# A change to a kernel

A Trainium2 kernel in raw Bass. Each change is traced through the code before it is run; then its result is given, and at the end why.

## The inputs

From the reference program:

~~~python
kernel_name = 'mk_adaln_ffn_d1_seqx_r4_a2b83c'
_drawn_inputs = setup_inputs
def setup_inputs(seed: int=0):
    np.random.seed(seed)
    _w = jnp.asarray
    def _rec_inputs():
        import jax
        import jax.numpy as jnp
        _rk = jax.random.key(seed)
        x = -7.109e-05 + 0.9999 * jax.random.normal(jax.random.fold_in(_rk, 1), (32, 64, 512), jnp.float32)
        _lenS = 64 - jax.random.randint(jax.random.fold_in(_rk, 7), (32,), 0, max(1, 64 // 4) + 1, jnp.int32)
        _lenS2 = 64 - jax.random.randint(jax.random.fold_in(_rk, 8), (32,), 0, max(1, 64 // 4) + 1, jnp.int32)
        itok_B_1_198 = jax.random.randint(jax.random.fold_in(_rk, 11), (32,), 1, 199, jnp.int32)
        return (x, itok_B_1_198)
    x, itok_B_1_198 = _rec_inputs()
    def _L0_cond_setup():
        import jax, jax.numpy as jnp
        import numpy as np
        B, C, T = (128, 64, 512)
        S, D = (200, 64)
        key = jax.random.key(seed)
        k1, k2, k3 = jax.random.split(key, 3)
        x = jax.random.normal(k1, (B, C, T), dtype=jnp.float32)
        conditions = jax.random.randint(k2, (B,), 0, S, dtype=jnp.int64)
        weights = jax.random.normal(k3, (S, C, D), dtype=jnp.float32) / jnp.sqrt(jnp.float32(C))
        return {'x': x, 'conditions': conditions, 'weights': weights}
    _L0_cond_all = _L0_cond_setup()
    _L0_cond_in = {k: v for k, v in _L0_cond_all.items() if k in ('weights',)}
    del _L0_cond_all
    def _L0_ffn_setup():
        import jax, jax.numpy as jnp
        import numpy as np
        E = 8
        CAPACITY_FACTOR = 1.25
        B, T, H, I = (4, 256, 512, 352)
        key = jax.random.key(seed)
        k0, k1, k2, k3, k4 = jax.random.split(key, 5)
        x = jax.random.normal(k0, (B, T, H), jnp.float32)
        Wr = jax.random.normal(k1, (E, H), jnp.float32) * 0.02
        Wg = jax.random.normal(k2, (E, I, H), jnp.float32) * 0.02
        Wu = jax.random.normal(k3, (E, I, H), jnp.float32) * 0.02
        Wd = jax.random.normal(k4, (E, H, I), jnp.float32) * 0.02
        return {'x': x, 'Wr': Wr, 'Wg': Wg, 'Wu': Wu, 'Wd': Wd}
    _L0_ffn_all = _L0_ffn_setup()
    _L0_ffn_in = {k: v for k, v in _L0_ffn_all.items() if k in ('Wr', 'Wg', 'Wu', 'Wd')}
    del _L0_ffn_all
    return {'x': x, 'itok_B_1_198': itok_B_1_198, 'L0_cond_weights': _L0_cond_in['weights'], 'L0_ffn_Wr': _L0_ffn_in['Wr'], 'L0_ffn_Wg': _L0_ffn_in['Wg'], 'L0_ffn_Wu': _L0_ffn_in['Wu'], 'L0_ffn_Wd': _L0_ffn_in['Wd']}
def setup_inputs(seed=0):
    import zlib
    import numpy as np
    out = dict(_drawn_inputs(seed))
    spreads = {}
    factors = {'L0_cond_weights': 4.589,
     'L0_ffn_Wr': 5.386,
     'L0_ffn_Wg': 4.656,
     'L0_ffn_Wu': 4.544,
     'L0_ffn_Wd': 4.542}
    for name, (base, spread) in spreads.items():
        noise = np.random.default_rng([zlib.crc32(name.encode()), seed]).standard_normal(out[name].shape)
        drawn = base * np.exp(spread * noise) if base else spread * noise
        out[name] = jnp.asarray(drawn.astype(out[name].dtype))
    for name, factor in factors.items():
        out[name] = (out[name] * factor).astype(out[name].dtype)
    return out
~~~

## The kernel

This version passes the check below. Parts that the changes do not touch are left out, as marked.

~~~python
from contextlib import ExitStack
import concourse.bass as bass
from concourse import mybir
B, C, D, H = 32, 64, 64, 512
N = B * D
S = 200
E, I = 8, 352
# ... lines 8 to 14 stand in the diff
IP = KI * P
IR = I - (KI - 1) * P
TPE = CAP // P
NT = E * TPE
A = TOP * TT
CQ = P // B
CP = C // CQ
FAR = 100000
UNIT = [(k * 2 * I, (k + 1) * 2 * I) for k in range(KH)] + [(KH * 2 * I, KH * 2 * I + KI * H)]
NU = len(UNIT)
# ... lines 25 to 41 stand in the diff
AHEAD = TPE
# ... lines 43 to 48 stand in the diff
ALU = mybir.AluOpType
# ... lines 50 to 56 stand in the diff
        def sb(name, shape, dt=F32):
# ... lines 58 to 75 stand in the diff
        row_i = sb("row_i", [P, 1], I32)
        part_i = sb("part_i", [P, 1], I32)
# ... lines 78 to 95 stand in the diff
        more = sb("more", [1, E], U16)
        rk = sb("rk", [P, E, A])
        warm = rk[:, :, :].rearrange("p e a -> p (e a)").bitcast(BF16)
        r1 = sb("r1", [P, A])
        over = sb("over", [P, A])
# ... lines 101 to 110 stand in the diff
        src_row = sb("src_row", [P, NT], U32)
        dst_row = sb("dst_row", [P, NT], U32)
        raw = sb("raw", [P, WC])
        whi = sb("whi", [P, 2, WC], F32R)
        wlo = sb("wlo", [P, 2, WC], F32R)
        xhi = sb("xhi", [P, 3, H], F32R)
        xlo = sb("xlo", [P, 3, H], F32R)
        g_sb = sb("g_sb", [P, I])
        h_sb = sb("h_sb", [P, IP])
# ... lines 120 to 139 stand in the diff
        warm_clear = sem("warm_clear")
        cond_in = sem("cond_in")
        wr_in = sem("wr_in")
        x_in = [sem(f"x_in{m}") for m in range(NM)]
# ... lines 144 to 163 stand in the diff
        oh_ok = sem("oh_ok")
        rank_ps = sem("rank_ps")
        more_ok = sem("more_ok")
        slot_ok = sem("slot_ok")
        what_ok = sem("what_ok")
# ... lines 169 to 177 stand in the diff
        raw_in = [sem(f"raw_in{u}") for u in range(NU)]
        whi_ok = sem("whi_ok")
        wlo0_ok = sem("wlo0_ok")
        wlo_ok = sem("wlo_ok")
        xg_in = [sem(f"xg_in{t}") for t in range(TPE)]
# ... lines 183 to 191 left out
        hlo_ok = sem("hlo_ok")
        y_ps = sem("y_ps")
        y_ok = sem("y_ok")
        y_out = [sem(f"y_out{t}") for t in range(TPE)]
        block = ctx.enter_context(nc.Block())
# ... lines 197 to 205 stand in the diff
            return tile(i, s) if isinstance(i, int) else FIRST
        def expert(i, s):
            return i * (PASS // TPE) + s // TPE
        def half_of(s):
            return (s // TPE) % 2
        def gate_up_banks(i, s):
            return bank[3:5] if known(i, s) == 1 else bank[5:7]
        def x_buffer(s):
            return 2 if s % TPE == TPE - 1 else s % TPE % 2
        def passed_over(eng, i, s, full, short):
            more_there = eng.value_load(more[0:1, bass.ds(expert(i, s), 1)])
# ... lines 217 to 236 left out
        def tile_before(eng, i, s, do):
            if s % TPE == 0:
# ... lines 239 to 242 left out
        def _(sp):
            def load_x(m):
                js = slice(m * 2, m * 2 + 2)
                sp.dma_start(x_sb[:, js, :], x_t[:, js, :]).then_inc(x_in[m], 16)
            sp.dma_start(condb[:, :], cond[:, :]).then_inc(cond_in, 16)
            load_x(0)
            load_x(1)
            sp.dma_start(wr_sb[:, :, :], wr[:, :, :]).then_inc(wr_in, 16)
# ... lines 251 to 264 stand in the diff
                    sp.dma_start(raw[:, a:b], wgu[bass.ds(e, 1), u * P:(u + 1) * P, :]
                                 .rearrange("o p i -> (o p) i")).then_inc(raw_in[u], 16)
                else:
                    full = (KI - 1) * P
                    sp.dma_start(raw[:, a:a + (KI - 1) * H].rearrange("p (c h) -> p c h", c=KI - 1),
                                 wd[bass.ds(e, 1), 0:full, :]
# ... lines 271 to 277 stand in the diff
            def init_out(q):
                for m in range(q * XR // 2, (q + 1) * XR // 2):
                    sp.wait_ge(x_in[m], 16)
                sp.dma_start(out_t[:, q * XR:(q + 1) * XR, :],
# ... lines 282 to 288 stand in the diff
                             xf_sb[:, bass.ds(m * 2, 2), :]).then_inc(xf_out, 16)
            for j in range(TT - 2, TT):
                sp.wait_ge(xf_ok, j + 1)
                sp.dma_start(xf_t[:, j:j + 1, :], xf_sb[:, j:j + 1, :]).then_inc(xf_out, 16)
            sp.wait_ge(xg_in[0], 16)
            for u in range(NU):
                sp.wait_ge(wlo0_ok, u + 1)
                load_unit(1, u)
            for t in range(AHEAD):
                sp.wait_ge(xg_in[t], 16)
            for q in range(EARLY_OUT, TT // XR):
                init_out(q)
            sp.dma_start(out[N:N + CAP, :].rearrange("(t p) h -> p t h", p=P),
                         x_sb[:, 0:TPE, :]).then_inc(out_init, 16)
            with sp.Fori(2, E) as e:
                for u in range(NU):
                    sp.wait_ge(wlo_ok, (e - 2) * NU + u + 1)
                    load_unit(e, u)
            for t in range(TPE):
                sp.wait_ge(y_out[t], 16 * E)
        @block.gpsimd
        def _(pool):
            nc.gpsimd.iota(row_i[:, :], [[0, 1]], base=0,
                           channel_multiplier=1).then_inc(consts, 1)
            nc.gpsimd.memset(ident[:, :], 0.0).then_inc(consts, 1)
            pool.wait_ge(consts, 2)
            nc.gpsimd.affine_select(out=ident[:, :], in_=ident[:, :], compare_op=ALU.not_equal,
                                    fill=1.0, base=0, pattern=[[-1, P]],
                                    channel_multiplier=1).then_inc(consts, 1)
            pool.wait_ge(cidx_ok, 1)
            nc.gpsimd.indirect_dma_start(
                out=wsel_sb[:, :], out_offset=None, in_=wcond[:, :],
                in_offset=bass.IndirectOffsetOnAxis(ap=cidx[:, 0:1], axis=0),
            ).then_inc(wsel_in, 16)
            nc.gpsimd.memset(upper[:, :], 1.0).then_inc(consts, 1)
            nc.gpsimd.memset(carry[:, :, :], 1.0).then_inc(consts, 1)
            pool.wait_ge(consts, IDENT + 2)
            nc.gpsimd.affine_select(out=upper[:, :], in_=upper[:, :], compare_op=ALU.is_ge,
                                    fill=0.0, base=0, pattern=[[1, P]],
                                    channel_multiplier=-1).then_inc(consts, 1)
            nc.gpsimd.memset(carry[:, :, 0:1], 0.0).then_inc(consts, 1)
# ... lines 330 to 349 stand in the diff
                if n >= TPE:
                    pool.wait_ge(y_ok, n - TPE + 1)
                nc.gpsimd.indirect_dma_start(
                    out=xg[:, n % TPE, :], out_offset=None, in_=xf_dram[:, :],
                    in_offset=bass.IndirectOffsetOnAxis(ap=src_row[:, n:n + 1], axis=0),
                ).then_inc(xg_in[n % TPE], 16)
            def scatter(n):
                if n % TPE == 0 and n > 0:
                    for q in range(TPE):
                        pool.wait_ge(y_out[q], 16 * (n // TPE))
                pool.wait_ge(y_ok, n + 1)
                nc.gpsimd.indirect_dma_start(
                    out=out[:, :], in_=y_sb[:, n % TPE, :], in_offset=None,
                    out_offset=bass.IndirectOffsetOnAxis(ap=dst_row[:, n:n + 1], axis=0),
                    compute_op=ALU.add,
                ).then_inc(y_out[n % TPE], 16)
# ... lines 366 to 368 left out
            for n in range(NT):
                if n + AHEAD < NT:
                    gather(n + AHEAD)
                if n == HELD:
                    pool.wait_ge(out_init, 16 * (TT // XR + 1))
                if n >= HELD:
                    for scattered in range(0 if n == HELD else n, n + 1):
# ... lines 376 to 406 stand in the diff
                nc.scalar.activation(xhi[:, x_buffer(s), :], ps_xT[:, :],
                                     ACT.Copy).then_inc(xhi_ok, n)
            def next_w_high(i, s):
                if 1 <= known(i, s) <= NT - TPE:
                    w_high((s - 1) % NU, ((s - 1) // NU + 1) % 2, expert(i, s - 1) + 1)
            def y_scale(i, s, n):
                act.wait_ge(y_ps, tile(i, s) + 1)
                if known(i, s) >= TPE:
                    act.wait_ge(y_out[s % TPE], expert(i, s) * 16)
                gates = xg[:, s % TPE, bass.ds(H + expert(i, s), 1)]
                nc.scalar.activation(y_sb[:, s % TPE, :], ps_y[s % 2][:, :], ACT.Copy,
                                     scale=gates).then_inc(y_ok, n)
            def step(i, s, n):
# ... lines 420 to 427 left out
                nc.scalar.activation(hhi[:, x_buffer(s), :], ps_hT[:, 0:IP],
                                     ACT.Copy).then_inc(hhi_ok, n)
                if known(i, s) > 0:
                    tile_before(act, i, s, y_scale)
            act.wait_ge(consts, IDENT)
            nc.scalar.activation(g_sb[:, 0:1], ident[:, 0:1], ACT.Silu).then_inc(silu_warm, 1)
            x_high(0, 0, 1)
            act.wait_ge(silu_warm, 1)
            act.wait_ge(more_ok, 1)
# ... lines 437 to 439 left out
        def _(dve):
            nc.vector.memset(warm[:, :], 0.0).then_inc(warm_clear, 1)
            dve.wait_ge(consts, 1)
            nc.vector.tensor_scalar(part_i[:, :], row_i[:, :], CQ - 1, None,
# ... lines 444 to 448 left out
            nc.vector.tensor_scalar(cidx[:, :], condb[:, :], float(CQ), part[:, :], ALU.mult,
                                    ALU.add).then_inc(cidx_ok, 1)
            nc.vector.memset(ohp[:, :, 0:1], 0.0).then_inc(oh_clear, 1)
            nc.vector.memset(raw[IR:P, DOWN + (KI - 1) * H:WC], 0.0).then_inc(pad_ok, 1)
            chain = [0]
            def link(ins):
# ... lines 455 to 540 stand in the diff
                                    ALU.arith_shift_right)
# ... lines 542 to 566 stand in the diff
                                           ALU.mult)
            dve.wait_ge(lists_ok, 1)
            link(nc.vector.tensor_scalar(odd[:, :], src_row[:, :], 1, C, ALU.logical_shift_right,
                                         ALU.bitwise_and))
# ... lines 571 to 582 stand in the diff
                dve.wait_ge(xhi_ok, tile(i, s) + 1)
                nc.vector.tensor_tensor(xlo[:, b, :], ps_xT[:, :], xhi[:, b, :].bitcast(F32),
                                        ALU.subtract).then_inc(xlo_ok, n)
            def next_w_low(i, s):
                if 1 <= known(i, s) <= NT - TPE:
                    a, b = UNIT[(s - 1) % NU]
                    half = ((s - 1) // NU + 1) % 2
                    dve.wait_ge(whi_ok, tile(i, s) + NU)
                    nc.vector.tensor_tensor(wlo[:, half, a:b], raw[:, a:b],
                                            whi[:, half, a:b].bitcast(F32),
                                            ALU.subtract).then_inc(wlo_ok, 1)
            def step(i, s, n):
# ... lines 595 to 597 left out
                nc.vector.tensor_tensor(h_sb[:, 0:I], g_sb[:, :], gate_up_banks(i, s)[1][:, 0:I],
                                        ALU.mult).then_inc(h_ok, n)
# ... lines 600 to 603 left out
                nc.vector.tensor_tensor(hlo[:, b, :], ps_hT[:, 0:IP], hhi[:, b, :].bitcast(F32),
                                        ALU.subtract).then_inc(hlo_ok, n)
# ... lines 606 to 609 left out
        def _(pe):
            def turned(j):
                if j in TURN_ACT:
                    pe.wait_ge(tT_act_ok, TURN_ACT.index(j) + 1)
                else:
                    pe.wait_ge(tT_dve_ok, TURN_DVE.index(j) + 1)
            def x_tile_turn(j):
                pe.wait_ge(x_in[j // 2], 16)
                if j >= XR:
                    turned(j - XR)
                for k in range(KH):
# ... lines 621 to 659 stand in the diff
                for q in (0, 1):
                    for n in (j, j + 1):
                        rows, cols = quadrants(n)[q]
                        last = nc.tensor.matmul(ps_xf[n % XR][cols, :], wq[rows, n, :],
                                                x_sb[rows, n, :], start=True, stop=True)
# ... lines 665 to 699 stand in the diff
            last.then_inc(rank_ps, 1)
            for j in range(BEFORE_RANKS, TT, 2):
                condition(j)
            pe.wait_ge(what_ok, 1)
# ... lines 704 to 719 stand in the diff
            def x_turn(i, s, n):
                pe.wait_ge(xg_in[s % TPE], (expert(i, s) + 1) * 16)
                if known(i, s) > 0:
                    pe.wait_ge(xlo_ok, tile(i, s) - n + 1)
                for k in range(KH):
                    last = nc.tensor.transpose(ps_xT[:, k * P:(k + 1) * P],
                                               xg[:, s % TPE, k * P:(k + 1) * P], ident[:, :])
                last.then_inc(xT_ps, n)
            def gate_up(i, s, n, ks):
                half, b = half_of(s), x_buffer(s)
                ps_gate, ps_up = gate_up_banks(i, s)
                for left, rights in ((xhi, (whi, wlo)), (xlo, (whi,))):
                    if 0 in ks:
                        pe.wait_ge(xhi_ok if left is xhi else xlo_ok, tile(i, s) + 1)
                    for k in ks:
                        g, u = UNIT[k][0], UNIT[k][0] + I
                        c = slice(k * P, (k + 1) * P)
                        for right in rights:
                            for ps, o in ((ps_gate, g), (ps_up, u)):
                                last = nc.tensor.matmul(
# ... lines 740 to 742 left out
                if KH - 1 in ks:
                    last.then_inc(gu_ps, n)
            def down(i, s, n, cs):
                half, b = half_of(s), x_buffer(s)
                if 0 in cs:
                    pe.wait_ge(hlo_ok, tile(i, s) + 1)
                    if known(i, s) == 0:
                        pe.wait_ge(wlo0_ok, NU)
# ... lines 751 to 754 left out
                for c in cs:
                    o = DOWN + c * H
                    for q, (left, right) in enumerate(((hhi, whi), (hhi, wlo), (hlo, whi))):
                        last = nc.tensor.matmul(ps_y[s % 2][:, :], left[:, b, c * P:(c + 1) * P],
# ... lines 759 to 761 left out
                if KI - 1 in cs:
                    last.then_inc(y_ps, n)
            def turn_h(i, s, n):
                pe.wait_ge(h_ok, tile(i, s) + 1)
                for c in range(KI):
                    last = nc.tensor.transpose(ps_hT[:, c * P:(c + 1) * P],
                                               h_sb[:, c * P:(c + 1) * P], ident[:, :])
                last.then_inc(hT_ps, n)
            def step(i, s, n):
                if known(i, s) == 0:
                    pe.wait_ge(wlo0_ok, KH)
                elif s % TPE == 0:
                    pe.wait_ge(wlo_ok, tile(i, s) - NU + 2)
# ... lines 775 to 792 left out
            pe.wait_ge(more_ok, 1)
            x_turn(0, 0, 1)
            over_slots(pe, step)
            tile_before(pe, PASSES, NT - PASS * PASSES, whole_down)
def kernel(x, itok_B_1_198, L0_cond_weights, L0_ffn_Wr, L0_ffn_Wg, L0_ffn_Wu, L0_ffn_Wd):
    import numpy as np
    import concourse.bacc as bacc
    from concourse.bass_utils import run_bass_kernel_spmd
    arrays = {
# ... lines 802 to 809 stand in the diff
    }
    arrays = {name: np.ascontiguousarray(a) for name, a in arrays.items()}
    nc = bacc.Bacc("TRN2", target_bir_lowering=False, num_devices=1)
    ins = [nc.dram_tensor(name, a.shape, mybir.dt.from_np(a.dtype), kind="ExternalInput").ap()
           for name, a in arrays.items()]
    out = nc.dram_tensor("out", (N + CAP, H), F32, kind="ExternalOutput").ap()
    build(nc, *ins, out)
    r = run_bass_kernel_spmd(nc, [arrays], core_ids=[0])
    return r.results[0]["out"][0:N].reshape(B, C, H)
~~~

## The check

Each version is built for the chip and then run in the instruction-level simulator with its race detector on. The run must end, and the outputs must be finite and agree with the reference within bounds. A version can fail by a data race, a semaphore race, a deadlock, NaN or inf, wrong values, a read of memory that it has not written, or a refusal by the build. The simulator fills memory that was never written with NaN and refuses most reads of bytes that still belong to an earlier tile. The race detector takes semaphore waits and drains, with what follows from them, as order. Queue order serves between TensorE's matmuls and transposes, except in the row-tile case below; on another engine it does not order a compute instruction's write after an earlier compute instruction's read, whatever the distance. It also counts as data races, when nothing orders them, two engines on one PSUM bank and 32-partition quadrant, reads included; two matmuls from different row tiles of one tiling mode into one bank and quadrant; and two Pool instructions in which different Q7 cores both read or both write the same 16 partitions, the cores being counted from each operand's start partition. A wait on an engine's compute instruction covers its earlier compute instructions. Most reads of SBUF or PSUM bytes last written under another tensor's name are refused, padding included.

## Change 1, to the kernel above

~~~diff
--- before.py
+++ after.py
@@ -8,7 +8,6 @@
 TOP = 2
 CAP = int(1.25 * (N * TOP / E))
 P = 128
-Q = 32
 TT = N // P
 KH = H // P
 KI = (I + P - 1) // P
@@ -25,17 +24,17 @@
 DOWN = UNIT[-1][0]
 WC = UNIT[-1][1]
 XR = 4
-GR = 4
-NG = TT // GR
 NM = TT // 2
 HALF = TT // 2
 HG = H + E
 AQ = 8
-BEFORE_RANKS = 8
+BEFORE_RANKS = 4
 EARLY_OUT = 1
 HELD = 3
+W0_EARLY = 2
+LG = ((0, 3), (3, 6), (6, NM))
 WARM_UP = 10
-KEEP_WARM = 18
+KEEP_WARM = 12
 PASS = 2 * TPE
 FIRST = TPE + 1
 PASSES = (NT - FIRST) // PASS
@@ -43,6 +42,7 @@
 F32 = mybir.dt.float32
 F32R = mybir.dt.float32r
 BF16 = mybir.dt.bfloat16
+F16 = mybir.dt.float16
 I32 = mybir.dt.int32
 U32 = mybir.dt.uint32
 U16 = mybir.dt.uint16
@@ -50,7 +50,6 @@
 ACT = mybir.ActivationFunctionType
 AX = mybir.AxisListType.X
 def build(nc, x, cond, wcond, wr, wgu, wd, out):
-    wsel_dram = nc.dram_tensor("wsel_dram", (B, C * D), F32, kind="Internal").ap()
     xf_dram = nc.dram_tensor("xf_dram", (N, HG), F32, kind="Internal").ap()
     ctx = ExitStack()
     with ctx:
@@ -58,18 +57,18 @@
             return ctx.enter_context(nc.sbuf_tensor(name, shape, dt))
         def pb(name):
             return ctx.enter_context(nc.psum_tensor(name, [P, 512], F32))
+        def pb2(name):
+            return ctx.enter_context(nc.psum_tensor(name, [P, 2, 512], F32))
         def sem(name):
             return ctx.enter_context(nc.semaphore(name))
         ident = sb("ident", [P, P])
         upper = sb("upper", [P, P], BF16)
         upper_odd = sb("upper_odd", [P, P], BF16)
-        join = sb("join", [2 * NT, NT])
         ones = sb("ones", [P, P], BF16)
         iota_e = sb("iota_e", [P, E])
-        iota_q = sb("iota_q", [P, P, AQ], BF16)
-        iota_t = sb("iota_t", [P, NT], BF16)
-        tile_of = sb("tile_of", [P, A, NT], BF16)
-        row1 = sb("row1", [P, 1])
+        iota_q = sb("iota_q", [P, P, AQ], F16)
+        iota_t = sb("iota_t", [P, NT, A], F16)
+        number = sb("number", [P, NT, A], F16)
         spare = sb("spare", [P, NT])
         carry = sb("carry", [P, E, A + 1])
         condb = sb("condb", [P, 1], I32)
@@ -78,18 +77,15 @@
         part = sb("part", [P, 1])
         cidx = sb("cidx", [P, 1], U32)
         wq = sb("wq", [P, TT, D])
-        wr_sb = sb("wr_sb", [P, KH, Q])
+        wr_sb = sb("wr_sb", [P, KH, E])
         x_sb = sb("x_sb", [P, TT, H])
-        xrT = sb("xrT", [P, NG, GR * P])
+        turned_sb = sb("turned_sb", [P, XR, KH, P])
         xr = sb("xr", [P, TT, E])
         lg = sb("lg", [P, TT, E])
-        mx = sb("mx", [P, TT])
         ex = sb("ex", [P, TT, E])
         sm = sb("sm", [P, TT])
-        gate = sb("gate", [P, TT, E])
         v8 = sb("v8", [P, TT, 8])
         i8 = sb("i8", [P, TT, 8], U32)
-        choice = sb("choice", [P, TOP, TT])
         ohp = sb("ohp", [P, E, A + 1], BF16)
         oh = ohp[:, :, 1:A + 1]
         run = sb("run", [P, E, A + 1])
@@ -101,10 +97,8 @@
         slot_f = sb("slot_f", [P, A])
         slot = sb("slot", [P, A], I32)
         slot_i = sb("slot_i", [P, 2, A], I32)
-        slot_tp = sb("slot_tp", [P, 2, A], BF16)
-        what = sb("what", [P, A, 2, NT], BF16)
-        pick_t = what[:, :, 0, :]
-        where = sb("where", [2 * NT, P])
+        slot_tp = sb("slot_tp", [P, 2, A], F16)
+        pick_t = sb("pick_t", [P, NT, A], F16)
         odd = sb("odd", [P, NT], U32)
         token = sb("token", [P, NT], U32)
         empty = sb("empty", [P, NT])
@@ -120,20 +114,23 @@
         hhi = sb("hhi", [P, 3, IP], F32R)
         hlo = sb("hlo", [P, 3, IP], F32R)
         tiles = sb("tiles", [P, TT * HG])
-        tT_sb = tiles[:, 0:TT * H].rearrange("p (g k c) -> p g k c", g=NG, k=KH)
         xf_sb = tiles[:, :].rearrange("p (j h) -> p j h", h=HG)
         xg = tiles[:, 0:TPE * HG].rearrange("p (t h) -> p t h", h=HG)
         y_sb = tiles[:, TPE * HG:TPE * (HG + H)].rearrange("p (t h) -> p t h", h=H)
-        wsel_sb = raw[:, 0:CP * D]
-        pick_p = (xrT[:, :, :].rearrange("p g c -> p (g c)").bitcast(BF16)
+        wsel_sb = tiles[:, 0:CP * D]
+        pick_p = (turned_sb[:, :, :, :].rearrange("p r k c -> p (r k c)").bitcast(F16)
                   .rearrange("p (g q a) -> p g q a", q=P, a=AQ))
-        bank = [pb(f"bank{n}") for n in range(8)]
+        low_banks = [pb(f"bank{n}") for n in range(4)]
+        ps_lg = pb2("bank4_5")
+        bank = low_banks + [ps_lg[:, 0, :], ps_lg[:, 1, :]] + [pb("bank6"), pb("bank7")]
         ps_tT = ps_xf = bank[0:XR]
-        ps_xrT, ps_xr, ps_lg = bank[5], bank[6], (bank[4], bank[7])
-        ps_rank, ps_slot, ps_total, ps_join = bank[5], bank[6], bank[7], bank[5]
+        ps_xr = bank[6:8]
+        ps_total = bank[6][:, 0:E * (A + 1)]
+        ps_slot = bank[6][:, 512 - NT:512]
+        ps_rank = bank[7][:, 0:E * A]
         ps_hT, ps_xT, ps_y = bank[7], bank[2], bank[0:2]
         consts = sem("consts")
-        CONSTS = 18
+        CONSTS = 14
         IDENT = 3
         UPPER = 6
         pad_ok = sem("pad_ok")
@@ -144,20 +141,18 @@
         part_ok = sem("part_ok")
         cidx_ok = sem("cidx_ok")
         wsel_in = sem("wsel_in")
-        wsel_out = sem("wsel_out")
-        wq_in = sem("wq_in")
+        wq_in = [sem(f"wq_in{g}") for g in range(len(LG))]
         tT_ps = sem("tT_ps")
         tT_act_ok = sem("tT_act_ok")
         tT_dve_ok = sem("tT_dve_ok")
-        xrT_ps = sem("xrT_ps")
-        xrT_ok = sem("xrT_ok")
         xr_ps = sem("xr_ps")
         xr_ok = sem("xr_ok")
         lg_ps = sem("lg_ps")
+        top_ok = sem("top_ok")
         sub_ok = sem("sub_ok")
+        gates_ok = sem("gates_ok")
         ex_ok = sem("ex_ok")
         route = sem("route")
-        gate_cols_ok = sem("gate_cols_ok")
         xf_ps = sem("xf_ps")
         xf_ok = sem("xf_ok")
         xf_out = sem("xf_out")
@@ -169,9 +164,6 @@
         pick_ok = sem("pick_ok")
         oh_clear = sem("oh_clear")
         odd_ok = sem("odd_ok")
-        choice_ok = sem("choice_ok")
-        where_ok = sem("where_ok")
-        join_ps = sem("join_ps")
         slot_ps = sem("slot_ps")
         lists_ok = sem("lists_ok")
         out_init = sem("out_init")
@@ -197,9 +189,10 @@
         x_t = x.rearrange("(j p) h -> p j h", p=P)
         xf_t = xf_dram.rearrange("(j p) h -> p j h", p=P)
         out_t = out[0:N, :].rearrange("(j p) h -> p j h", p=P)
-        wsel_t = wsel_dram.rearrange("(j t) (c d) -> (t c) j d", t=2, d=D)
-        TURN_ACT = [j for j in range(TT) if j % 2 == 0 or j == TT - 1]
-        TURN_DVE = [j for j in range(TT) if j not in TURN_ACT]
+        TURN_DVE = [1, 4, 7, 10, 13]
+        TURN_ACT = [j for j in range(TT) if j not in TURN_DVE]
+        def lg_of(j):
+            return ps_lg[:, j % 2, j // 2 * E:(j // 2 + 1) * E]
         def tile(i, s):
             return i * PASS + s
         def known(i, s):
@@ -251,14 +244,20 @@
             sp.wait_ge(x_in[0], 16)
             load_x(2)
             load_x(3)
+            sp.wait_ge(x_in[1], 16)
+            load_x(4)
+            def group_of(j):
+                return [g for g, (a, b) in enumerate(LG) if a * 2 <= j < b * 2][0]
+            def place(j):
+                sp.dma_start(wq[:, j, :], wsel_sb[j * 2 * CQ:(j + 1) * 2 * CQ, :]
+                             .rearrange("q (c d) -> q c d", d=D)).then_inc(wq_in[group_of(j)], 16)
             sp.wait_ge(wsel_in, 16)
-            for j in range(TT):
-                sp.dma_start(wq[:, j, :],
-                             wsel_sb[j * 8:(j + 1) * 8, :].rearrange("q (c d) -> q c d", d=D)).then_inc(wq_in, 16)
-            load_x(4)
-            load_x(5)
-            load_x(6)
-            load_x(7)
+            for m in range(5, NM):
+                for j in range((m - 5) * 4, (m - 4) * 4):
+                    place(j)
+                load_x(m)
+            for j in range(12, TT):
+                place(j)
             def load_unit(e, u):
                 a, b = UNIT[u]
                 if u < KH:
@@ -271,7 +270,6 @@
                                  .rearrange("o (c p) h -> p (o c) h", p=P)).then_inc(raw_in[u], 16)
                     sp.dma_start(raw[0:IR, a + (KI - 1) * H:b], wd[bass.ds(e, 1), full:I, :]
                                  .rearrange("o p h -> (o p) h")).then_inc(raw_in[u], 16)
-            sp.wait_ge(wq_in, 256)
             sp.wait_ge(pad_ok, 1)
             for u in range(NU):
                 load_unit(0, u)
@@ -282,7 +280,7 @@
                              x_sb[:, q * XR:(q + 1) * XR, :]).then_inc(out_init, 16)
             for q in range(EARLY_OUT):
                 init_out(q)
-            sp.wait_ge(gate_cols_ok, 1)
+            sp.wait_ge(gates_ok, 1)
             with sp.Fori(0, TT // 2 - 1) as m:
                 sp.wait_ge(xf_ok, m * 2 + 2)
                 sp.dma_start(xf_t[:, bass.ds(m * 2, 2), :],
@@ -330,20 +328,13 @@
             nc.gpsimd.memset(ones[:, :], 1.0).then_inc(consts, 1)
             nc.gpsimd.memset(h_sb[:, I:IP], 0.0).then_inc(consts, 1)
             for t, pattern, base, step in (
-                    (iota_e[:, :], [[1, E]], 0, 0), (row1[:, :], [[0, 1]], 1, 1),
-                    (tile_of[:, :, :], [[0, TOP], [1, TT], [0, NT]], 0, 0),
-                    (iota_t[:, :], [[1, NT]], 0, 0),
+                    (iota_e[:, :], [[1, E]], 0, 0),
+                    (number[:, :, :], [[0, NT], [0, TOP], [P, TT]], 1, 1),
+                    (iota_t[:, :, :], [[1, NT], [0, A]], 0, 0),
                     (iota_q[:, :, :], [[1, P], [0, AQ]], 0, 0),
                     (spare[:, :], [[0, E], [P, TPE]], N, 1)):
                 nc.gpsimd.iota(t, pattern, base=base, channel_multiplier=step,
                                allow_small_or_imprecise_dtypes=True).then_inc(consts, 1)
-            pool.wait_ge(consts, CONSTS - 3)
-            nc.gpsimd.memset(join[:, :], 0.0).then_inc(consts, 1)
-            for n, (fill, base) in enumerate(((1.0, 0), (float(P), -NT))):
-                pool.wait_ge(consts, CONSTS - 2 + n)
-                nc.gpsimd.affine_select(out=join[:, :], in_=join[:, :], compare_op=ALU.not_equal,
-                                        fill=fill, base=base, pattern=[[-1, NT]],
-                                        channel_multiplier=1).then_inc(consts, 1)
             pool.wait_ge(lists_ok, 1)
             pool.wait_ge(xf_out, 16 * (TT // 2 + 1))
             def gather(n):
@@ -376,31 +367,31 @@
                         scatter(scattered)
         @block.scalar
         def _(act):
-            def exps(h):
-                act.wait_ge(sub_ok, h + 1)
-                js = slice(h * HALF, (h + 1) * HALF)
-                nc.scalar.activation(ex[:, js, :], lg[:, js, :], ACT.Exp).then_inc(ex_ok, 1)
             def xf_copy(n, s):
                 act.wait_ge(xf_ps, n + 1)
                 nc.scalar.activation(xf_sb[:, bass.ds(n, 1), 0:H], ps_xf[s][:, :].unsqueeze(1),
                                      ACT.Copy).then_inc(xf_ok, 1)
             for j in TURN_ACT:
                 act.wait_ge(tT_ps, j + 1)
-                nc.scalar.activation(tT_sb[:, j // GR, :, j % GR * P:(j % GR + 1) * P],
+                if j >= XR:
+                    act.wait_ge(xr_ps, j - XR + 1)
+                nc.scalar.activation(turned_sb[:, j % XR, :, :],
                                      ps_tT[j % XR][:, :].rearrange("p (k c) -> p k c", k=KH),
                                      ACT.Copy).then_inc(tT_act_ok, 1)
-            for h in range(2):
-                exps(h)
+            def w_high(u, half, e):
+                a, b = UNIT[u]
+                act.wait_ge(raw_in[u], (e + 1) * (16 if u < KH else 32))
+                nc.scalar.activation(whi[:, half, a:b], raw[:, a:b], ACT.Copy).then_inc(whi_ok, 1)
+            for u in range(W0_EARLY):
+                w_high(u, 0, 0)
+            act.wait_ge(sub_ok, 1)
+            nc.scalar.activation(ex[:, :, :], lg[:, :, :], ACT.Exp).then_inc(ex_ok, 1)
             for n in range(XR):
                 xf_copy(n, n)
             with act.Fori(1, TT // XR) as i:
                 for s in range(XR):
                     xf_copy(i * XR + s, s)
-            def w_high(u, half, e):
-                a, b = UNIT[u]
-                act.wait_ge(raw_in[u], (e + 1) * (16 if u < KH else 32))
-                nc.scalar.activation(whi[:, half, a:b], raw[:, a:b], ACT.Copy).then_inc(whi_ok, 1)
-            for u in range(NU):
+            for u in range(W0_EARLY, NU):
                 w_high(u, 0, 0)
             def x_high(i, s, n):
                 act.wait_ge(xT_ps, tile(i, s) + 1)
@@ -455,86 +446,84 @@
                 chain[0] += 1
                 ins.then_inc(route, 1)
                 dve.wait_ge(route, chain[0])
-            def gates_first(h):
+            def turn_copy(j):
+                dve.wait_ge(tT_ps, j + 1)
+                if j >= XR:
+                    dve.wait_ge(xr_ps, j - XR + 1)
+                nc.vector.tensor_copy(
+                    turned_sb[:, j % XR, :, :],
+                    ps_tT[j % XR][:, :].rearrange("p (k c) -> p k c", k=KH)).then_inc(tT_dve_ok, 1)
+            def xr_copy(m):
+                dve.wait_ge(xr_ps, m * 2 + 2)
+                nc.vector.tensor_copy(
+                    xr[:, m * 2:m * 2 + 2, :], ps_xr[m % 2][:, 0:2 * E]
+                    .rearrange("p (j e) -> p j e", e=E)).then_inc(xr_ok, 1)
+            def top_two(g):
+                dve.wait_ge(lg_ps, g + 1)
+                tiles_of = range(LG[g][0] * 2, LG[g][1] * 2)
+                for j in tiles_of:
+                    last = nc.vector.max(v8[:, j, :], lg_of(j))
+                link(last)
+                for j in tiles_of:
+                    last = nc.vector.max_index(i8[:, j, :], v8[:, j, :], lg_of(j))
+                last.then_inc(top_ok, 1)
+                dve.wait_ge(top_ok, g + 1)
+            top = i8[:, :, 0:TOP].rearrange("p j c -> p c j")
+            def one_hot(h):
                 js = slice(h * HALF, (h + 1) * HALF)
-                wide = [P, HALF, E]
-                dve.wait_ge(lg_ps, (h + 1) * NG)
-                lg_v = ps_lg[h][:, 0:HALF * E].rearrange("p (j e) -> p j e", e=E)
-                link(nc.vector.reduce_max(mx[:, js], lg_v, AX))
-                nc.vector.tensor_tensor(lg[:, js, :], lg_v,
-                                        mx[:, js].unsqueeze(2).broadcast_to(wide),
-                                        ALU.subtract).then_inc(sub_ok, 1)
-            def gates(h):
-                js = slice(h * HALF, (h + 1) * HALF)
-                wide = [P, HALF, E]
-                dve.wait_ge(ex_ok, h + 1)
-                link(nc.vector.reduce_sum(sm[:, js], ex[:, js, :], AX))
-                link(nc.vector.reciprocal(sm[:, js], sm[:, js]))
-                link(nc.vector.tensor_tensor(gate[:, js, :], ex[:, js, :],
-                                             sm[:, js].unsqueeze(2).broadcast_to(wide), ALU.mult))
-                for j in range(h * HALF, (h + 1) * HALF):
-                    last = nc.vector.max(v8[:, j, :], gate[:, j, :])
-                link(last)
-                for j in range(h * HALF, (h + 1) * HALF):
-                    last = nc.vector.max_index(i8[:, j, :], v8[:, j, :], gate[:, j, :])
-                link(last)
-            def xrT_copy(g):
-                dve.wait_ge(xrT_ps, g + 1)
-                nc.vector.tensor_copy(xrT[:, g, :], ps_xrT[:, :]).then_inc(xrT_ok, 1)
-            def xr_sum(g):
-                dve.wait_ge(xr_ps, g + 1)
-                js = slice(g * GR, (g + 1) * GR)
-                parts = ps_xr[:, :].rearrange("p (j k c) -> p j c k", j=GR, k=KH)
-                nc.vector.reduce_sum(xr[:, js, :], parts[:, :, 0:E, :], AX).then_inc(xr_ok, 1)
-            def tT_copy(j):
-                dve.wait_ge(tT_ps, j + 1)
-                nc.vector.tensor_copy(
-                    tT_sb[:, j // GR, :, j % GR * P:(j % GR + 1) * P],
-                    ps_tT[j % XR][:, :].rearrange("p (k c) -> p k c", k=KH)).then_inc(tT_dve_ok, 1)
-            for j in TURN_DVE[0:2]:
-                tT_copy(j)
+                wide = [P, E, TOP, HALF]
+                nc.vector.tensor_tensor(
+                    oh.rearrange("p e (c j) -> p e c j", c=TOP)[:, :, :, js],
+                    iota_e[:, :].unsqueeze(2).unsqueeze(3).broadcast_to(wide),
+                    top[:, :, js].unsqueeze(1).broadcast_to(wide),
+                    ALU.is_equal).then_inc(oh_ok, 1)
             dve.wait_ge(consts, UPPER)
             nc.vector.tensor_copy(upper_odd[:, :], upper[:, :]).then_inc(odd_ok, 1)
             dve.wait_ge(odd_ok, 1)
             nc.vector.memset(upper_odd[0:C, C:P], 0.0).then_inc(odd_ok, 1)
             nc.vector.memset(upper_odd[C:P, 0:C], 1.0).then_inc(odd_ok, 1)
-            for g in range(NG):
-                for j in TURN_DVE[2 * g + 2:2 * g + 3]:
-                    tT_copy(j)
-                xrT_copy(g)
-                for j in TURN_DVE[2 * g + 3:2 * g + 4]:
-                    tT_copy(j)
-                if g == NG - 1:
-                    gates_first(0)
-                xr_sum(g)
-            gates(0)
-            gates_first(1)
-            gates(1)
+            for m in range(NM):
+                for j in TURN_DVE:
+                    if j // 2 == m:
+                        turn_copy(j)
+                if m >= 1:
+                    xr_copy(m - 1)
+                if m == 5:
+                    top_two(0)
             dve.wait_ge(consts, CONSTS)
-            wide = [P, E, TOP, TT]
-            top = i8[:, :, 0:TOP].rearrange("p j c -> p c j")
-            nc.vector.tensor_tensor(oh.rearrange("p e (c j) -> p e c j", c=TOP),
-                                    iota_e[:, :].unsqueeze(2).unsqueeze(3).broadcast_to(wide),
-                                    top.unsqueeze(1).broadcast_to(wide),
-                                    ALU.is_equal).then_inc(oh_ok, 1)
-            nc.vector.tensor_copy(choice[:, :, :], top).then_inc(choice_ok, 1)
-            ch = choice[:, :, :].rearrange("p c j -> p (c j)")
-            nc.vector.tensor_copy(xf_sb[:, :, H:HG], gate[:, :, :]).then_inc(gate_cols_ok, 1)
-            dve.wait_ge(choice_ok, 1)
+            top_two(1)
+            one_hot(0)
+            xr_copy(NM - 1)
+            top_two(2)
+            wide = [P, TT, E]
+            nc.vector.tensor_tensor(lg[:, :, :].rearrange("p (j o) e -> p j o e", o=2),
+                                    ps_lg[:, :, 0:HALF * E].rearrange("p o (j e) -> p j o e", e=E),
+                                    v8[:, :, 0:1].rearrange("p (j o) e -> p j o e", o=2)
+                                    .broadcast_to([P, HALF, 2, E]),
+                                    ALU.subtract).then_inc(sub_ok, 1)
+            one_hot(1)
+            dve.wait_ge(ex_ok, 1)
+            link(nc.vector.reduce_sum(sm[:, :], ex[:, :, :], AX))
+            link(nc.vector.reciprocal(sm[:, :], sm[:, :]))
+            nc.vector.tensor_tensor(xf_sb[:, :, H:HG], ex[:, :, :],
+                                    sm[:, :].unsqueeze(2).broadcast_to(wide),
+                                    ALU.mult).then_inc(gates_ok, 1)
+            dve.wait_ge(oh_ok, 2)
             dve.wait_ge(rank_ps, 1)
-            within = ps_rank[:, 0:E * A].rearrange("p (e a) -> p e a", e=E)
+            within = ps_rank.rearrange("p (e a) -> p e a", e=E)
             def flat(t):
                 return t[:, :, :].rearrange("p e a -> p (e a)")
             link(nc.vector.tensor_tensor_scan(flat(run), flat(carry),
-                                              ps_total[:, 0:E * (A + 1)], 0.0,
+                                              ps_total, 0.0,
                                               ALU.mult, ALU.add))
             link(nc.vector.tensor_tensor(rk[:, :, :], run[:, :, 0:A], within, ALU.add))
             link(nc.vector.tensor_tensor(rk[:, :, :], rk[:, :, :], oh, ALU.mult))
             link(nc.vector.reduce_sum(r1[:, :], rk[:, :, :].rearrange("p e a -> p a e"), AX))
             nc.vector.tensor_scalar(over[:, :], r1[:, :], float(CAP), float(FAR),
                                     ALU.is_gt, ALU.mult)
-            link(nc.vector.scalar_tensor_tensor(slot_f[:, :], ch, float(CAP), r1[:, :],
-                                                ALU.mult, ALU.add))
+            link(nc.vector.scalar_tensor_tensor(
+                slot_f[:, :].rearrange("p (c j) -> p c j", c=TOP), top, float(CAP),
+                r1[:, :].rearrange("p (c j) -> p c j", c=TOP), ALU.mult, ALU.add))
             link(nc.vector.scalar_tensor_tensor(slot[:, :], over[:, :], -1.0, slot_f[:, :],
                                                 ALU.add, ALU.add))
             nc.vector.tensor_scalar(slot_i[:, 0, :], slot[:, :], P.bit_length() - 1, None,
@@ -542,25 +531,29 @@
             link(nc.vector.tensor_scalar(slot_i[:, 1, :], slot[:, :], P - 1, None, ALU.bitwise_and))
             nc.vector.tensor_copy(slot_tp[:, :, :], slot_i[:, :, :]).then_inc(slot_ok, 1)
             dve.wait_ge(slot_ok, 1)
-            nc.vector.tensor_scalar(more[:, :].unsqueeze(2), run[0:1, :, A:A + 1],
-                                    -float((TPE - 1) * P), 0.0,
-                                    ALU.add, ALU.max).then_inc(more_ok, 1)
-            wide = [P, A, NT]
-            link(nc.vector.tensor_tensor(pick_t, iota_t[:, :].unsqueeze(1).broadcast_to(wide),
-                                         slot_tp[:, 0, :].unsqueeze(2).broadcast_to(wide),
+            wide = [P, NT, A]
+            link(nc.vector.tensor_tensor(pick_t[:, :, :], iota_t[:, :, :],
+                                         slot_tp[:, 0, :].unsqueeze(1).broadcast_to(wide),
                                          ALU.is_equal))
-            link(nc.vector.tensor_tensor(what[:, :, 1, :], pick_t, tile_of[:, :, :], ALU.mult))
-            nc.vector.tensor_scalar(pick_t, pick_t, row1[:, :], None,
+            nc.vector.tensor_tensor(pick_t[:, :, :], pick_t[:, :, :], number[:, :, :],
                                     ALU.mult).then_inc(what_ok, 1)
             for q in range(A // AQ):
                 nc.vector.tensor_tensor(
                     pick_p[:, q, :, :], iota_q[:, :, :],
                     slot_tp[:, 1, q * AQ:(q + 1) * AQ].unsqueeze(1).broadcast_to([P, P, AQ]),
                     ALU.is_equal).then_inc(pick_ok, 1)
+            nc.vector.tensor_scalar(more[:, :].unsqueeze(2), run[0:1, :, A:A + 1],
+                                    -float((TPE - 1) * P), 0.0,
+                                    ALU.add, ALU.max).then_inc(more_ok, 1)
+            def w0_low(u):
+                a, b = UNIT[u]
+                dve.wait_ge(whi_ok, u + 1)
+                nc.vector.tensor_tensor(wlo[:, 0, a:b], raw[:, a:b], whi[:, 0, a:b].bitcast(F32),
+                                        ALU.subtract).then_inc(wlo0_ok, 1)
+            for u in range(W0_EARLY):
+                w0_low(u)
             dve.wait_ge(slot_ps, 1)
-            nc.vector.tensor_copy(where[:, :], ps_slot[0:2 * NT, 0:P]).then_inc(where_ok, 1)
-            dve.wait_ge(join_ps, 1)
-            got = ps_join[:, 0:NT]
+            got = ps_slot
             nc.vector.tensor_scalar(src_row[:, :], got, -1.0, 0.0, ALU.add,
                                     ALU.max).then_inc(lists_ok, 1)
             nc.vector.scalar_tensor_tensor(empty[:, :], got, 0.0, spare[:, :], ALU.is_equal,
@@ -571,12 +564,7 @@
             link(nc.vector.tensor_tensor(token[:, :], src_row[:, :], odd[:, :], ALU.bitwise_xor))
             nc.vector.tensor_tensor(dst_row[:, :], token[:, :], empty[:, :],
                                     ALU.add).then_inc(lists_ok, 1)
-            def w0_low(u):
-                a, b = UNIT[u]
-                dve.wait_ge(whi_ok, u + 1)
-                nc.vector.tensor_tensor(wlo[:, 0, a:b], raw[:, a:b], whi[:, 0, a:b].bitcast(F32),
-                                        ALU.subtract).then_inc(wlo0_ok, 1)
-            for u in range(KH):
+            for u in range(W0_EARLY, KH):
                 w0_low(u)
             def x_low(i, s, n):
                 b = x_buffer(s)
@@ -621,39 +609,28 @@
                     last = nc.tensor.transpose(ps_tT[j % XR][:, k * P:(k + 1) * P],
                                                x_sb[:, j, k * P:(k + 1) * P], ident[:, :])
                 last.then_inc(tT_ps, 1)
-            def router(g):
-                for j in range(g * GR, (g + 1) * GR):
-                    turned(j)
-                if g >= 1:
-                    pe.wait_ge(xrT_ok, g)
+            def router(j):
+                turned(j)
+                if j >= 4:
+                    pe.wait_ge(xr_ok, j // 2 - 1)
                 for k in range(KH):
-                    last = nc.tensor.matmul(ps_xrT[k * Q:(k + 1) * Q, :], wr_sb[:, k, :],
-                                            tT_sb[:, g, k, :], start=True, stop=True)
-                last.then_inc(xrT_ps, 1)
-            def turn(g):
-                pe.wait_ge(xrT_ok, g + 1)
-                if g >= 1:
-                    pe.wait_ge(xr_ok, g)
-                for j in range(GR):
-                    last = nc.tensor.transpose(ps_xr[:, j * P:(j + 1) * P],
-                                               xrT[:, g, j * P:(j + 1) * P], ident[:, :])
+                    last = nc.tensor.matmul(ps_xr[j // 2 % 2][:, j % 2 * E:(j % 2 + 1) * E],
+                                            turned_sb[:, j % XR, k, :],
+                                            wr_sb[:, k, :], start=(k == 0), stop=(k == KH - 1))
                 last.then_inc(xr_ps, 1)
             def quadrants(j):
                 low, high = slice(0, C), slice(C, P)
                 return ((low, low), (high, high)) if j % 2 == 0 else ((low, high), (high, low))
             def logits(g):
-                pe.wait_ge(xr_ok, g + 1)
-                pe.wait_ge(wq_in, 256)
-                for odd in range(2):
-                    if 2 * g + odd > 0:
-                        pe.wait_ge(lg_ps, 2 * g + odd)
-                    for j in range(g * GR + odd, (g + 1) * GR, 2):
-                        c = j % HALF * E
-                        for rows, cols in quadrants(j):
-                            last = nc.tensor.matmul(ps_lg[j // HALF][cols, c:c + E],
-                                                    wq[rows, j, :], xr[rows, j, :],
-                                                    start=True, stop=True)
-                    last.then_inc(lg_ps, 1)
+                pe.wait_ge(xr_ok, LG[g][1])
+                pe.wait_ge(wq_in[g], 16 * (LG[g][1] - LG[g][0]) * 2)
+                if g > 0:
+                    pe.wait_ge(top_ok, g)
+                for j in range(LG[g][0] * 2, LG[g][1] * 2):
+                    for rows, cols in quadrants(j):
+                        last = nc.tensor.matmul(lg_of(j)[cols, :], wq[rows, j, :], xr[rows, j, :],
+                                                start=True, stop=True)
+                last.then_inc(lg_ps, 1)
             def condition(j):
                 if j >= XR:
                     pe.wait_ge(xf_ok, j - XR + 2)
@@ -665,35 +642,32 @@
                 last.then_inc(xf_ps, 2)
             pe.wait_ge(warm_clear, 1)
             for _ in range(WARM_UP):
-                nc.tensor.matmul(ps_lg[0][:, :], warm[:, 0:P], warm[:, :], start=True, stop=True)
+                nc.tensor.matmul(bank[4], warm[:, 0:P], warm[:, :], start=True, stop=True)
             pe.wait_ge(consts, IDENT)
-            for j in range(GR):
-                x_tile_turn(j)
-            pe.wait_ge(wr_in, 16)
-            for g in range(NG):
-                if g < NG - 1:
-                    x_tile_turn((g + 1) * GR)
-                    x_tile_turn((g + 1) * GR + 1)
-                else:
+            for m in range(NM):
+                x_tile_turn(m * 2)
+                x_tile_turn(m * 2 + 1)
+                if m == 1:
+                    pe.wait_ge(wr_in, 16)
+                if m == NM - 1:
+                    logits(1)
+                if m >= 1:
+                    router(m * 2 - 2)
+                    router(m * 2 - 1)
+                if m == 5:
                     logits(0)
-                router(g)
-                if g < NG - 1:
-                    x_tile_turn((g + 1) * GR + 2)
-                    x_tile_turn((g + 1) * GR + 3)
-                else:
-                    logits(1)
-                turn(g)
-            for g in range(2, NG):
-                logits(g)
+            router(TT - 2)
+            router(TT - 1)
+            logits(2)
             for j in range(0, BEFORE_RANKS, 2):
                 condition(j)
             pe.wait_ge(consts, CONSTS)
-            pe.wait_ge(oh_ok, 1)
+            pe.wait_ge(oh_ok, 2)
             pe.wait_ge(oh_clear, 1)
             o = ohp[:, :, :].rearrange("p e a -> p (e a)")
-            nc.tensor.matmul(ps_total[:, 0:E * (A + 1)], ones[:, :], o, start=True, stop=True)
+            nc.tensor.matmul(ps_total, ones[:, :], o, start=True, stop=True)
             pe.wait_ge(odd_ok, 3)
-            within = ps_rank[:, 0:E * A].rearrange("p (e a) -> p e a", e=E)
+            within = ps_rank.rearrange("p (e a) -> p e a", e=E)
             for o_j, left in enumerate((upper, upper_odd)):
                 last = nc.tensor.matmul(within[:, :, o_j::2], left[:, :], oh[:, :, o_j::2],
                                         start=True, stop=True)
@@ -704,16 +678,12 @@
             for a in range(A):
                 if a % AQ == 0:
                     pe.wait_ge(pick_ok, a // AQ + 1)
-                last = nc.tensor.matmul(ps_slot[0:2 * NT, 0:P],
-                                        what[:, a, :, :].rearrange("p w t -> p (w t)"),
-                                        pick_p[:, a // AQ, :, a % AQ],
+                last = nc.tensor.matmul(ps_slot, pick_p[:, a // AQ, :, a % AQ], pick_t[:, :, a],
                                         start=(a == 0), stop=(a == A - 1))
             last.then_inc(slot_ps, 1)
-            pe.wait_ge(where_ok, 1)
-            nc.tensor.matmul(ps_join[:, 0:NT], where[:, :], join[:, :], start=True,
-                             stop=True).then_inc(join_ps, 1)
             for _ in range(KEEP_WARM):
-                nc.tensor.matmul(ps_hT[:, :], ones[:, :],
+                nc.tensor.matmul(ps_hT[:, :], iota_q[:, 0:P // AQ, :]
+                                 .rearrange("p q a -> p (q a)"),
                                  iota_q[:, 0:H // AQ, :].rearrange("p q a -> p (q a)"),
                                  start=True, stop=True)
             pe.wait_ge(xf_ok, TT)
@@ -802,8 +772,7 @@
         "x": np.asarray(x).reshape(B * C, H),
         "cond": np.repeat(np.asarray(itok_B_1_198).reshape(B, 1), CQ, axis=0),
         "wcond": np.asarray(L0_cond_weights).reshape(S * CQ, CP * D),
-        "wr": np.pad(np.asarray(L0_ffn_Wr).T.reshape(KH, P, E).transpose(1, 0, 2),
-                     ((0, 0), (0, 0), (0, Q - E))),
+        "wr": np.asarray(L0_ffn_Wr).T.reshape(KH, P, E).transpose(1, 0, 2),
         "wgu": np.concatenate([np.asarray(w).transpose(0, 2, 1) for w in (L0_ffn_Wg, L0_ffn_Wu)],
                               axis=2),
         "wd": np.asarray(L0_ffn_Wd).transpose(0, 2, 1),
~~~

### Trace

**Step 1. The hunks in order.**
- Constants: `Q`, `GR`, `NG` go; `LG`, `W0_EARLY`, `F16` arrive; `BEFORE_RANKS` becomes 4.
- Buffers: `turned_sb` replaces `xrT`/`tT_sb`; `iota_t`, `number`, `pick_t` are F16 `[P, NT, A]`; `wsel_sb` moves from `raw` to `tiles`; `pick_p` moves onto `turned_sb`.
- PSUM: banks 4 and 5 become one tensor `ps_lg`; `ps_xr` is banks 6 and 7; `ps_total` and `ps_slot` share bank 6; `ps_rank` is bank 7.
- Semaphores: `wq_in` per group, `top_ok`, `gates_ok`; `CONSTS` 14.
- SP: placements interleaved with x loads.
- Pool: fewer iotas, no `join`.
- ACT: `w_high` for units 0 and 1 before the single Exp.
- DVE: `top_two` on raw logits, `one_hot` by halves, new lists, `more` later, `w0_low` split.
- PE: per-tile router, `logits` by group, lists in one product, new `KEEP_WARM` operands.
- Host: `wr` unpadded.

**Step 2. Shapes.** N=2048, TT=16, CAP=640, TPE=5, NT=40, A=32, KH=4, NM=8. `turned_sb` holds 4·4·128 = 2048 fp32, or 4096 F16; `pick_p` needs 4·128·8 = 4096. `wsel_sb` is 1024 of the 8320 columns of `tiles`. PSUM is 4+2+2 = 8 banks. Host `wr` is `[128,4,8]` and `wr_sb` is `[P, KH, E]`. SBUF shrinks, since `what`, `tile_of`, `join` and `where` leave.

**Step 3. consts.** Three for row and ident, `upper` and `carry` memsets (5), affine (6), `carry` column (7), `ones` (8), `h_sb` (9), five iotas: 14. That equals `CONSTS`.

**Step 4. Placement counts.** The loop places j 0-3, 4-7, 8-11, then 12-15. Groups hold 6, 6 and 4 tiles, so 96, 96 and 64; `16 * (LG[g][1] - LG[g][0]) * 2` gives the same. Each wait is the group's full total, so no partial count can satisfy it.

**Step 5. Can anything overwrite `wsel_sb` before its placements read it?** DVE writes `xf_sb[:, :, H:HG]`, which includes columns 512-519. That write follows `ex_ok`, hence `sub_ok`, hence `lg_ps` 3, which PE raises only after all three `wq_in` waits. ACT's `xf_copy` waits on `xf_ps`, raised after `logits(2)`. Both of these writers are ordered. The name is `tiles` throughout.

**Step 6. Router pipeline, first trips.** PE m=0 turns 0 and 1; m=1 turns 2 and 3, then routes 0 (ACT copy) and 1 (DVE copy). m=2 turns 4 and 5 after `turned(0)` and `turned(1)`, then routes 2 and 3. At m=3, router 4 needs `xr_ok` ≥ 1: DVE's `xr_copy(0)` sits in its m=1 trip and needs `xr_ps` 2, already raised. The write of tile 4 into slot 0 waits for `xr_ps` ≥ 1, so router 0 has read it.

**Step 7. Middle and last trips.** PE m=5 turns 10, 11, routes 8 (`xr_ok` ≥ 3) and 9, then `logits(0)` with `xr_ok` ≥ 3. DVE m=5 does `turn_copy(10)`, `xr_copy(4)` at `xr_ps` 10, then `top_two(0)`. At m=6 DVE's `turn_copy(13)` needs `tT_ps` 14, which PE gives before its m=6 routers. PE m=7 runs `logits(1)`: `xr_ok` ≥ 6 is `xr_copy(5)` (`xr_ps` 12, from m=6), `top_ok` ≥ 1 is done. Routers 12 and 13 let `xr_copy(6)` go; `top_two(1)`, `one_hot(0)`, `xr_copy(7)` after router 15; then `logits(2)` with `xr_ok` 8 and `top_ok` 2. No cycle appears. ACT's order 0,2,3,5,6,8,… asks, for example, tile 9 for `xr_ps` 6, reached at m=3.

**Step 8. Banks 6 and 7 in the router.** Tiles 2m and 2m+1 go to bank 6+m%2 at columns 0:8 and 8:16. The odd tile's `start` clears bits of the whole bank, as the Trainium skill's PSUM page says, but the even tile's group is already complete, and data stays. Writing m+2 waits `xr_ok` ≥ m+1, so the reader of m is finished.

**Step 9. Do the logits put different row tiles into one bank and quadrant?** `lg_of` picks bank 4+j%2. Even j maps low rows to low partitions and high to high; odd j crosses them, in bank 5 only. Each bank and quadrant thus sees one row tile. The removed `lg_ps` waits between parities are no longer needed. DVE reads of group g are finished before group g+1 by `top_ok`.

**Step 10. DVE on logits.** `max` reads 8 elements; `max_index` follows a `link`. Subtraction is monotone, and so is softmax, so the top two agree up to rounding. The subtract maps j=2·jj+o on all operands: PSUM `p o (j e)`, `lg` and `v8` with `o=2`. Each has at most three free dims, with one tensor from PSUM. `one_hot(0)` covers j 0-7 and tiles 0-11 are ready; `one_hot(1)` follows `top_ok` 3. PE waits `oh_ok` 2.

**Step 11. Exactness in F16.** `number` is 1+p+128j, at most 2048, exact in an 11-bit significand. Slot tiles of dropped tokens are near 100000/128 ≈ 781-821, exact and never below 40. The product sums at most one nonzero per slot, so `got` is token+1 or 0, which suits `src_row` = got−1. Column order c·16+j matches pattern `[0, TOP], [P, TT]`.

**Step 12. Bank sharing in ranks and lists.** `ps_total` (columns 0:264) is read by the scan before `what_ok`; PE writes `ps_slot` (472:512) only after `what_ok`. No other group opens bank 6 during the 32 accumulations. `ps_total` and `ps_rank` overwrite banks 6 and 7 after `oh_ok` 2, beyond every `xr_copy`. `pick_p` overwrites `turned_sb` after `rank_ps`, beyond all routers.

**Step 13. Could the first gate/up product hit bank 6 while `got` is still being read?** Tile 0 uses `bank[5:7]`. Its step begins with `pe.wait_ge(wlo0_ok, KH)`, and units 2 and 3 of `w0_low` are issued on DVE after both reads of `got`. A wait on an engine's compute instruction covers its earlier compute instructions, so the read is over. The `KEEP_WARM` products go to bank 7, whose `within` readers finished before `pick_ok`; both operands are F16 and initialised.

**Step 14. Early weights.** ACT waits `raw_in`, which SP feeds after `pad_ok` with no dependence on ACT or PE. DVE's `ex_ok` wait therefore resolves. PE's `condition(4)` waits `xf_ok` 2, which ACT gives after Exp; PE has sent `logits(2)` and the ranks by then only needs `oh_ok`, which precedes `ex_ok`. `w0_low(0)`, `(1)` find `whi_ok` 1 and 2. `more` moves but still precedes its waiters on `more_ok`.

**Step 15. Unseen lines.** Unprinted lines of the step functions could not be checked for the merged bank object; `bank[4]` and `bank[5]` slice like `[P, 512]` views in every printed use.

**Step 16. Weighing.** No fault was found. The riskiest new access is `ps_slot` in bank 6 against tile 0's gate/up banks, closed by `pe.wait_ge(wlo0_ok, KH)`; next is `wsel_sb` under the gate columns, closed by the `wq_in` waits. Small residual risks are operand rules for `max` on PSUM slices and the F16 iota. The forecast is a pass.

Verdict before the run: it passes the check (chance of passing: 83 in 100).

### Result

The version passed the check. It also gave the right result on a Trainium2 chip.

## Why change 1 passed

A near version failed with a data race:

~~~text
PsumBankConflict: PSUM bank conflict (core 0): DVE READ(bank6) and the earlier PE WRITE(bank6) both use PSUM bank 6, partitions 0-31, and nothing orders them: the earlier instruction is PE instruction #48 and engine DVE is only synchronized with PE instructions through #34.
Prior Instruction I-1653 :  PE Matmult out=[dt.float32@bank6_set+24:[[512, 128], [1, 8]]] in=[dt.float32@wr_sb_set+8:[[32, 128], [1, 8]], dt.float32@turned_sb_set+1664:[[2048, 128], [1, 128]]] start_tensor_calc=False stop_tensor_calc=False tile_size=(128, 128) tile_position=(0, 0) 
[cut]
~~~

From that version to this one (the hunks that bear on the fault; 8 others are left out):

~~~diff
--- before.py
+++ after.py
@@ -124,6 +125,6 @@
         bank = low_banks + [ps_lg[:, 0, :], ps_lg[:, 1, :]] + [pb("bank6"), pb("bank7")]
         ps_tT = ps_xf = bank[0:XR]
-        ps_xr = bank[6][:, 0:TT * E]
-        ps_total = bank[6][:, TT * E:TT * E + E * (A + 1)]
+        ps_xr = bank[6:8]
+        ps_total = bank[6][:, 0:E * (A + 1)]
         ps_slot = bank[6][:, 512 - NT:512]
         ps_rank = bank[7][:, 0:E * A]
@@ -453,14 +457,16 @@
                 dve.wait_ge(xr_ps, m * 2 + 2)
                 nc.vector.tensor_copy(
-                    xr[:, m * 2:m * 2 + 2, :], ps_xr[:, m * 2 * E:(m * 2 + 2) * E]
+                    xr[:, m * 2:m * 2 + 2, :], ps_xr[m % 2][:, 0:2 * E]
                     .rearrange("p (j e) -> p j e", e=E)).then_inc(xr_ok, 1)
-            def top_two(m):
-                dve.wait_ge(lg_ps, m + 1)
-                for j in (m * 2, m * 2 + 1):
+            def top_two(g):
+                dve.wait_ge(lg_ps, g + 1)
+                tiles_of = range(LG[g][0] * 2, LG[g][1] * 2)
+                for j in tiles_of:
                     last = nc.vector.max(v8[:, j, :], lg_of(j))
                 link(last)
-                for j in (m * 2, m * 2 + 1):
+                for j in tiles_of:
                     last = nc.vector.max_index(i8[:, j, :], v8[:, j, :], lg_of(j))
-                link(last)
+                last.then_inc(top_ok, 1)
+                dve.wait_ge(top_ok, g + 1)
             top = i8[:, :, 0:TOP].rearrange("p j c -> p c j")
             def one_hot(h):
@@ -608,6 +612,9 @@
             def router(j):
                 turned(j)
+                if j >= 4:
+                    pe.wait_ge(xr_ok, j // 2 - 1)
                 for k in range(KH):
-                    last = nc.tensor.matmul(ps_xr[:, j * E:(j + 1) * E], turned_sb[:, j % XR, k, :],
+                    last = nc.tensor.matmul(ps_xr[j // 2 % 2][:, j % 2 * E:(j % 2 + 1) * E],
+                                            turned_sb[:, j % XR, k, :],
                                             wr_sb[:, k, :], start=(k == 0), stop=(k == KH - 1))
                 last.then_inc(xr_ps, 1)
~~~

The pair that could break most easily is PE's router products against DVE's `xr_copy`, which drains them while PE runs ahead. The deciding rule is the Trainium skill's: two engines must not access one PSUM bank and 32-partition quadrant at once, reads included, even at other columns; the message reports such a conflict.

In the near version `ps_xr` was one bank-6 slice. Its message names a PE write at `bank6_set+24` with `turned_sb_set+1664`: 24 = 3·8 and 1664 = 3·512 + 128, so router tile 3 at k=1. The DVE instruction is not named, but it must be `xr_copy(0)`, which waits only for `xr_ps` 2, that is, tiles 0 and 1: each later copy waits for `xr_ps` 4 or more, which covers tile 3.

Here `ps_xr[j // 2 % 2]` puts tiles 2 and 3 in bank 7 while `xr_copy(0)` reads bank 6. Tile 4 returns to bank 6 behind `pe.wait_ge(xr_ok, j // 2 - 1)`, value 1, so that read is over; tile 14 waits for 6, so `xr_copy(5)` has left bank 7. Logits have the like guard, `pe.wait_ge(top_ok, g)`, in banks 4 and 5. In the kernel before the change, `ps_xr` writes were held by `pe.wait_ge(xr_ok, g)`.

The trace in hindsight. Step 8 decided it: alternating banks plus the `xr_ok` wait, the very lines the near version lacked. It gave the bank as 6+m%2 but left unsaid what this buys: pair m+1 is written in the other bank while pair m is read. Step 16 ranked `ps_slot` riskiest instead.

Step 11 is false at "≈ 781-821": a dropped slot is 99999 + 640e + rank, with rank 641 to at most 2048, so 100640 to 106527, tiles 786 to at most 832. These are still exact in F16 and above 39, so its conclusion stands. Its "`got` is token+1" is also false for odd tiles: `got` is the row of `xf_dram` plus 1, and there the row has the two halves of 64 exchanged, which the `bitwise_xor` into `token` undoes; `src_row` = got−1 is still the row that the gather needs. The other counts (14 increments, 96/96/64, 264 and 472:512) recount correctly.

Step 15 rests on left-out lines. The result settles that, and the doubts about `max` on PSUM slices and the F16 iota.

To carry over. When a PSUM result is drained by another engine while TensorE continues, check that each next write goes to another bank or quadrant, or waits for the drain; separate columns of one bank and quadrant do not suffice.
